# A change to a kernel

A Trainium2 kernel in raw Bass. Each change is traced through the code before it is run; then its result is given, and at the end why.

## The inputs

From the reference program:

~~~python
kernel_name = 'mk_recurrent_d1_jaxref_r4_e008f3'
_drawn_inputs = setup_inputs
def setup_inputs(seed: int=0):
    np.random.seed(seed)
    _w = jnp.asarray
    def _L0_attn_setup():
        import jax, jax.numpy as jnp
        import numpy as np
        D_MODEL = 256
        N_STATE = 256
        def _ssm_scan(A, B_x):
            a = jnp.broadcast_to(A, B_x.shape)
            def combine(c1, c2):
                a1, b1 = c1
                a2, b2 = c2
                return (a1 * a2, a2 * b1 + b2)
            _, h = jax.lax.associative_scan(combine, (a, B_x), axis=1)
            return h
        key = jax.random.key(seed)
        k_x, k_A, k_Bw, k_Bb, k_Cw, k_Cb = jax.random.split(key, 6)
        x = jax.random.normal(k_x, (8, 512, D_MODEL), dtype=jnp.float32)
        log_A = jax.random.normal(k_A, (N_STATE,), dtype=jnp.float32) * 0.1 - 1.0
        bnd_B = 1.0 / np.sqrt(D_MODEL)
        B_w = jax.random.uniform(k_Bw, (N_STATE, D_MODEL), minval=-bnd_B, maxval=bnd_B, dtype=jnp.float32)
        B_b = jax.random.uniform(k_Bb, (N_STATE,), minval=-bnd_B, maxval=bnd_B, dtype=jnp.float32)
        bnd_C = 1.0 / np.sqrt(N_STATE)
        C_w = jax.random.uniform(k_Cw, (D_MODEL, N_STATE), minval=-bnd_C, maxval=bnd_C, dtype=jnp.float32)
        C_b = jax.random.uniform(k_Cb, (D_MODEL,), minval=-bnd_C, maxval=bnd_C, dtype=jnp.float32)
        return {'x': x, 'log_A': log_A, 'B_w': B_w, 'B_b': B_b, 'C_w': C_w, 'C_b': C_b}
    _L0_attn_in = _L0_attn_setup()
    def _L0_ffn_setup():
        import jax, jax.numpy as jnp
        import numpy as np
        B, S, H, I, E, TOP_K = (1, 512, 256, 512, 8, 2)
        key = jax.random.key(seed)
        ks = jax.random.split(key, 6)
        x = jax.random.normal(ks[0], (B, S, H), dtype=jnp.float32)
        Wr = jax.random.normal(ks[1], (H, E), dtype=jnp.float32) * (1.0 / np.sqrt(H))
        br = jnp.zeros((E,), dtype=jnp.float32)
        W1 = jax.random.normal(ks[2], (E, H, I), dtype=jnp.float32) * (1.0 / np.sqrt(H))
        W3 = jax.random.normal(ks[3], (E, H, I), dtype=jnp.float32) * (1.0 / np.sqrt(H))
        W2 = jax.random.normal(ks[4], (E, I, H), dtype=jnp.float32) * (1.0 / np.sqrt(I))
        return {'x': x, 'Wr': Wr, 'br': br, 'W1': W1, 'W3': W3, 'W2': W2}
    _L0_ffn_in = _L0_ffn_setup()
    _d = {'L0_attn_x': _L0_attn_in['x'], 'L0_attn_log_A': _L0_attn_in['log_A'], 'L0_attn_B_w': _L0_attn_in['B_w'], 'L0_attn_B_b': _L0_attn_in['B_b'], 'L0_attn_C_w': _L0_attn_in['C_w'], 'L0_attn_C_b': _L0_attn_in['C_b'], 'L0_ffn_Wr': _L0_ffn_in['Wr'], 'L0_ffn_br': _L0_ffn_in['br'], 'L0_ffn_W1': _L0_ffn_in['W1'], 'L0_ffn_W3': _L0_ffn_in['W3'], 'L0_ffn_W2': _L0_ffn_in['W2']}
    _x0 = _d['L0_attn_x']
    _d['L0_attn_x'] = jax.random.normal(jax.random.fold_in(jax.random.key(seed), 1), (8, 1024, 256), dtype=_x0.dtype)
    del _x0
    return _d
def setup_inputs(seed=0):
    import zlib
    import numpy as np
    out = dict(_drawn_inputs(seed))
    spreads = {'L0_ffn_br': (0.0, 0.293)}
    factors = {'L0_attn_log_A': 64.0, 'L0_attn_B_b': 8.0, 'L0_attn_C_b': 6.491}
    for name, (base, spread) in spreads.items():
        noise = np.random.default_rng([zlib.crc32(name.encode()), seed]).standard_normal(out[name].shape)
        drawn = base * np.exp(spread * noise) if base else spread * noise
        out[name] = jnp.asarray(drawn.astype(out[name].dtype))
    for name, factor in factors.items():
        out[name] = (out[name] * factor).astype(out[name].dtype)
    return out
~~~

## The kernel

This version passes the check below. Parts that the changes do not touch are left out, as marked.

~~~python
from contextlib import ExitStack, contextmanager
import concourse.bass as bass
from concourse import mybir
P = 128
BATCH, SEQ, D = 8, 1024, 256
E, I = 8, 512
N_STATE = 256
EPS = 1e-5
T = BATCH * SEQ
TILES = T // P
CT = 4
CHUNKS = TILES // CT
CW = CT * P
KD = D // P
ROW = D + 2
KI = I // P
KN = N_STATE // P
TW = 2 * P
EXP_TILES = 2 * T // TW + E - 1
SLOT_TILES = EXP_TILES * TW // P
SLOTS = SLOT_TILES * P
PAIRS = 2 * TILES
W_COLS = 2 * KD * I + KI * D
W3_AT, W2_AT = KD * I, 2 * KD * I
W_PARTS = ((0, KD * I), (W3_AT, KD * I), (W2_AT, KI * D))
LO_AT = W2_AT
LN_GROUPS = ((0, 2), (2, 4), (4, 8), (8, 12), (12, 14), (14, 16))
LN_GROUP = [n for n, (a, b) in enumerate(LN_GROUPS) for c in range(a, b)]
XN_HOME = CHUNKS - 2
# ... lines 30 to 42 stand in the diff
        yield n * step + start
def build(nc, x, log_A, B_w, B_b, C_w, C_b, Wr, br, W1, W3, W2, out):
    f32, f32r, bf16, i32 = mybir.dt.float32, mybir.dt.float32r, mybir.dt.bfloat16, mybir.dt.int32
    ALU, ACT, AX = mybir.AluOpType, mybir.ActivationFunctionType, mybir.AxisListType
    x_v = x.rearrange("b (j p) d -> p (b j) d", p=P)
    out_v = out.rearrange("b (j p) d -> p (b j) d", p=P)
    xn_rows = nc.dram_tensor("xn_rows", [T + TW, ROW], f32).ap()
    xn_v = xn_rows[0:T, 0:D].rearrange("(j p) d -> p j d", p=P)
    weights_v = xn_rows[0:T, D:ROW].rearrange("(j p) k -> p j k", p=P)
    y_rows = nc.dram_tensor("y_rows", [T + TW, D], f32).ap()
    y_v = y_rows[0:T, :].rearrange("(j p) d -> p j d", p=P)
    ctx = ExitStack()
    with ctx:
        def sb(name, shape, dt, where=ctx):
            return where.enter_context(nc.sbuf_tensor(name, shape, dt))
        def sem(name):
            return ctx.enter_context(nc.semaphore(name))
        x_sb = sb("x_sb", [P, TILES, D], f32)
        h_sb = sb("h_sb", [P, BATCH * KN * SEQ], f32)
        ident = sb("ident", [P, P], f32)
        token_idx = sb("token_idx", [P, SLOT_TILES], i32)
        choice_of = sb("choice_of", [P, SLOT_TILES], f32)
        new_expert = sb("new_expert", [P, EXP_TILES], i32)
        weights = sb("weights", [P, TILES, 2], f32)
        A_sb = sb("A_sb", [P, KN], f32)
        Bb_sb = sb("Bb_sb", [P, KN], f32)
        with ExitStack() as head:
            xnT = sb("xnT", [P, CHUNKS, KD, CW], f32, head)
            scratch = sb("scratch", [P, 2 * CT * D], f32, head)
            BwT = sb("BwT", [P, KD, N_STATE], f32, head)
            Wr_sb = sb("Wr_sb", [P, KD, E], f32, head)
            Wr_q = sb("Wr_q", [P, KD, Q], f32, head)
            stats = sb("stats", [P, 4, CT, 6], f32, head)
            meanvar = sb("meanvar", [P, CHUNKS, CT, 2], f32, head)
            rstd = sb("rstd", [P, CHUNKS, CT], f32, head)
# ... lines 78 to 86 stand in the diff
            xg = sb("xg", [P, XG_RING, 2, ROW], f32, mid)
            xh = sb("xh", [P, KD * TW], f32r, mid)
            xl = sb("xl", [P, KD * TW], f32r, mid)
            hbuf = sb("hbuf", [P, KI * TW], f32, mid)
            hh = sb("hh", [P, 2, KI * TW], f32r, mid)
            hl = sb("hl", [P, 2, KI * TW], f32r, mid)
            y_sb = sb("y_sb", [P, Y_RING, 2, D], f32, mid)
            y_low = sb("y_low", [P, 2, D], f32, mid)
            w_slot = sb("w_slot", [P, SLOT_TILES], f32, mid)
        with ExitStack() as tail:
            Cw_raw = sb("Cw_raw", [P, KD, N_STATE], f32, tail)
            Cb_raw = sb("Cb_raw", [P, D], f32, tail)
            CwT = sb("CwT", [P, KN * D], f32, tail)
            Cb_rows = sb("Cb_rows", [P, 2 * D], f32r, tail)
            Cb_hi = sb("Cb_hi", [P, D], f32r, tail)
            pick = sb("pick", [P, P], f32r, tail)
            pad_to_weights = sb("pad_to_weights", [P, W_COLS - 2 * KN * D - 4 * D - P], f32, tail)
            yy = sb("yy", [P, CHUNKS, CT * D], f32, tail)
        del pad_to_weights
# ... lines 106 to 112 stand in the diff
            at = cursor[0]
            cursor[0] += cols
            assert cursor[0] <= BATCH * KN * SEQ
            v = h_sb[:, at:at + cols]
            return v if dt == f32 else v.bitcast(dt)
        Bw_raw = xnT[:, CHUNKS - 1, 0, :].rearrange("p (k d) -> p k d", k=KN)
# ... lines 119 to 141 stand in the diff
        bank = [ctx.enter_context(nc.psum_tensor(f"bank{n}", [P, 512], f32)) for n in range(8)]
        ps_logitsT, ps_logits = bank[6], (bank[4], bank[5], bank[7], bank[6])
        ps_rank, ps_count = bank[5], bank[6]
        ps_edges, ps_hist, ps_cum, ps_val = bank[7], bank[5], bank[6], bank[7]
        ps_gate, ps_up, ps_xT, ps_y = (bank[0], bank[1]), (bank[2], bank[3]), bank[4], (bank[5], bank[7])
        x_loaded = [sem(f"x_loaded{c}") for c in range(CHUNKS)]
        small_loaded = sem("small_loaded")
        bw_loaded = sem("bw_loaded")
        xn_stored = [sem(f"xn_stored{b}") for b in range(BATCH)]
        consts_ready = sem("consts_ready")
        pool_step = sem("pool_step")
        A_ready = sem("A_ready")
        BwT_psum, BwT_ready = sem("BwT_psum"), sem("BwT_ready")
        stats_ready, meanvar_ready, root_ready, rstd_ready = sem("stats_ready"), sem("meanvar_ready"), sem("root_ready"), sem("rstd_ready")
        xn_dve_ready, xn_pool_ready, xn_act_ready = sem("xn_dve_ready"), sem("xn_pool_ready"), sem("xn_act_ready")
        xnT_psum, xnT_ready, router_done = sem("xnT_psum"), sem("xnT_ready"), sem("router_done")
        Wr_ready, logitsT_ready, logits_psum = sem("Wr_ready"), sem("logitsT_ready"), sem("logits_psum")
# ... lines 159 to 168 stand in the diff
        raw_loaded = [sem(f"raw_loaded{n}") for n in (1, 3, 2)]
        w_high = [sem(f"w_high{n}") for n in (1, 3, 2)]
        w_low = [sem(f"w_low{n}") for n in (1, 3, 2)]
        xg_loaded = [sem(f"xg_loaded{q}") for q in range(XG_RING)]
        xT_psum, xh_ready, xl_ready = sem("xT_psum"), sem("xh_ready"), sem("xl_ready")
# ... lines 174 to 180 stand in the diff
        CwT_ready, Cb_hi_ready, Cb_ready = sem("CwT_ready"), sem("Cb_hi_ready"), sem("Cb_ready")
        y_loaded = [sem(f"y_loaded{c}") for c in range(CHUNKS)]
        s_psum = sem("s_psum")
        g_ready, u_ready, out_ready = sem("g_ready"), sem("u_ready"), sem("out_ready")
        out_stored = sem("out_stored")
        def h_half(g0, q):
            return h_sb[:, bass.ds(g0 * SEQ, KN * SEQ)].rearrange("p (m s) -> p m s", m=KN)[:, :, q * CW:(q + 1) * CW]
        def wait_apart(eng, semaphore, value):
            eng.wait_ge(semaphore, value)
            eng.sem_inc(waits_passed, 1)
        def w_part(n, low):
            at, cols = W_PARTS[n]
            if n == 2:
                return W_sb[:, 2 * at:2 * (at + cols)].rearrange("p (k s d) -> p k s d", k=KI, s=2)[:, :, low, :]
            return W_sb[:, low * LO_AT + at:low * LO_AT + at + cols]
        def raw_part(n):
            at, cols = W_PARTS[n]
# ... lines 198 to 200 left out
        def _(eng):
# ... lines 202 to 207 left out
            for c in range(CHUNKS):
                wait_xn(c)
                eng.dma_start(xn_v[:, c * CT:(c + 1) * CT, :], xn_of(c)).then_inc(xn_stored[c // 2], 16)
            W_v = (W1.rearrange("e (k p) i -> p e k i", p=P), W3.rearrange("e (k p) i -> p e k i", p=P),
                   W2.rearrange("e (k p) d -> p e k d", p=P))
            def zero_rows():
                eng.wait_ge(zeros_ready, 1)
                for n in range(ZERO_PARTS):
                    j = TILES // ZERO_PARTS
                    eng.dma_start(y_v[:, n * j:(n + 1) * j, :], zeros[:, 0:D].unsqueeze(1).broadcast_to([P, j, D])).then_inc(rows_zeroed, 16)
                for rows in (xn_rows, y_rows):
# ... lines 219 to 233 stand in the diff
            for row in CB_ROWS:
                eng.dma_start(Cb_raw[row:row + 1, :], C_b.rearrange("(a n) -> a n", a=1)).then_inc(c_loaded, 16)
            eng.wait_ge(tile_done, EXP_TILES)
            for q in range(Y_RING):
                eng.wait_ge(y_stored[q], 32 * len(range(q, EXP_TILES, Y_RING)))
# ... lines 239 to 243 left out
            for n in range(2):
                at = (CHUNKS - 1) * CT + n * CT // 2
                eng.wait_ge(out_ready, 2 * CHUNKS - 1 + n)
                eng.dma_start(out_v[:, at:at + CT // 2, :], x_sb[:, at:at + CT // 2, :]).then_inc(out_stored, 16)
            eng.wait_ge(out_stored, 16 * (CHUNKS + 1))
        @block.gpsimd
        def _(eng):
            done = [0]
            def link(ins):
# ... lines 253 to 273 stand in the diff
                wait_apart(eng, rstd_ready, LN_GROUP[c] + 1)
                for t in POOL_TILES:
# ... lines 276 to 282 stand in the diff
            tile_no = iota_f[:, 0:EXP_TILES]
            link(eng.tensor_scalar(pool_t, tile_no, starts[:, 1:2], None, ALU.is_equal))
            for e in range(2, E):
                link(eng.tensor_scalar(pool_u, tile_no, starts[:, e:e + 1], float(e), ALU.is_equal, ALU.mult))
# ... lines 287 to 293 stand in the diff
                                           in_offset=bass.IndirectOffsetOnAxis(ap=token_idx[:, 2 * i + t:2 * i + t + 1], axis=0))\
                       .then_inc(xg_loaded[i % XG_RING], 16)
            def scatter(i):
                wait_apart(eng, y_ready, i + 1)
                if i:
                    eng.wait_ge(y_stored[(i - 1) % Y_RING], 32 * ((i - 1) // Y_RING + 1))
                for t in range(2):
                    eng.indirect_dma_start(out=y_rows,
                                           out_offset=bass.IndirectOffsetOnAxis(ap=token_idx[:, 2 * i + t:2 * i + t + 1], axis=0),
                                           in_=y_sb[:, i % Y_RING, t, :], in_offset=None, bounds_check=T + TW - 1, oob_is_err=True,
                                           compute_op=ALU.add)\
                       .then_inc(y_stored[i % Y_RING], 16)
            eng.wait_ge(tables_ready, 1)
# ... lines 307 to 313 stand in the diff
            for i in range(EXP_TILES):
                if i + XG_RING < EXP_TILES:
                    wait_apart(eng, slot_weighed, i + 1)
                    gather(i + XG_RING)
                scatter(i)
        @block.scalar
        def _(eng):
# ... lines 321 to 324 left out
            eng.dma_start(br_sb[:, :], br.rearrange("(a e) -> a e", a=1).broadcast_to([P, E])).then_inc(small_loaded, 16)
            def keep_xnT(c):
                eng.wait_ge(xnT_psum, c + 1)
                for k in range(KD):
                    last = eng.activation(xnT[:, c, k, :], bank[c % 2 * 2 + k][:, :], ACT.Copy)
                last.then_inc(xnT_ready, 1)
            def keep_logits(g):
# ... lines 332 to 334 left out
                eng.activation(logitsT[:, g % 2 * CW:(g % 2 + 1) * CW], ps_logitsT[:, :], ACT.Copy).then_inc(logitsT_ready, 1)
            def take_root(n):
                a, b = LN_GROUPS[n]
                eng.wait_ge(meanvar_ready, n + 1)
                eng.activation(root[:, a * CT:b * CT].rearrange("p (c t) -> p c t", t=CT), meanvar[:, a:b, :, 1], ACT.Sqrt,
                               bias=eps_sb[:, :]).then_inc(root_ready, 1)
            def scale_xn(c):
                eng.wait_ge(rstd_ready, LN_GROUP[c] + 1)
                for t in ACT_TILES:
                    last = eng.activation(xn_of(c)[:, t, :], x_sb[:, c * CT + t, :], ACT.Identity,
                                          scale=rstd[:, c, t:t + 1], bias=shift[:, c, t:t + 1])
# ... lines 346 to 349 left out
            eng.activation(BwT[:, :, :], bank[5][:, :].rearrange("p (k n) -> p k n", k=KD), ACT.Copy).then_inc(BwT_ready, 1)
            eng.wait_ge(small_loaded, 64)
            eng.activation(Wr_q[:, :, 0:E], Wr_sb[:, :, :], ACT.Copy).then_inc(Wr_ready, 1)
# ... lines 353 to 357 left out
                    take_root(LN_GROUP[c + 1])
                if c >= 7 and c % 4 == 3:
                    keep_logits(c // 4 - 1)
            keep_xnT(CHUNKS - 1)
# ... lines 362 to 368 stand in the diff
            for c in range(BX_BEFORE):
                if c == 2:
                    eng.wait_ge(top2_ready, 1)
                    eng.activation(weights[:, :, 1], m2, ACT.Exp).then_inc(ratio_ready, 1)
                if c == 3:
                    eng.activation(A_sb[:, :], A_sb[:, :], ACT.Sigmoid).then_inc(A_ready, 1)
                    eng.wait_ge(weights_ready, 1)
# ... lines 376 to 403 stand in the diff
                return eng.value_load(new_expert[0:1, bass.ds(i, 1)], min_val=0, max_val=E - 1)
            def high_if(e, n):
# ... lines 406 to 423 stand in the diff
            def silu(i, n):
                if not isinstance(i, int) or i:
                    eng.wait_ge(hl_ready, 2 * i + (n - 1))
                eng.wait_ge(gate_psum, 2 * i + (n + 1))
# ... lines 428 to 431 left out
            def keep_y_low(i):
                eng.wait_ge(slot_weighed, i + 1)
                for t in range(2):
                    eng.activation(y_low[:, t, :], ps_y[t][:, D:2 * D], ACT.Identity, scale=w_slot[:, bass.ds(2 * i + t, 1)]).then_inc(y_low_ready, 1)
# ... lines 436 to 475 left out
            eng.wait_ge(tile_done, EXP_TILES)
# ... lines 477 to 481 left out
        def _(eng):
            done = [0]
            def link(ins, between=lambda: None):
                done[0] += 1
                ins.then_inc(dve_step, 1)
                between()
                eng.wait_ge(dve_step, done[0])
# ... lines 489 to 498 left out
            def invert_root(n, a, b, between):
                mean, var = meanvar[:, a:b, :, 0], meanvar[:, a:b, :, 1]
                r0, t0, t1 = (v[:, at + a * CT:at + b * CT].rearrange("p (c t) -> p c t", t=CT)
# ... lines 502 to 508 left out
                eng.scalar_tensor_tensor(out=shift[:, a:b, :], in0=mean, scalar=-1.0, in1=r, op0=ALU.mult, op1=ALU.mult).then_inc(rstd_ready, 1)
# ... lines 510 to 528 left out
            def tiles(v):
# ... lines 530 to 535 left out
            eng.wait_ge(xn_stored[BATCH - 1], 32)
# ... lines 537 to 553 left out
            eng.tensor_tensor(m2, m2, m1, ALU.subtract).then_inc(top2_ready, 1)
# ... lines 555 to 559 left out
            eng.tensor_tensor(w2, w2, w1, ALU.subtract).then_inc(weights_ready, 1)
# ... lines 561 to 572 left out
            link(eng.tensor_scalar(base, starts, float(TW), None, ALU.mult))
            eng.tensor_tensor(T3, T3, per_expert(base), ALU.add)
            link(eng.tensor_tensor(T0, T0, per_expert(base), ALU.add))
            eng.tensor_tensor(T1, T1, T3, ALU.mult).then_inc(slots_ready, 1)
            link(eng.tensor_tensor(T2, T2, T3, ALU.mult))
            by_choice = slot.rearrange("p (j k) -> p j k", k=2)
            eng.tensor_reduce(by_choice[:, :, 0], T1, AX.X, ALU.add)
            link(eng.tensor_reduce(by_choice[:, :, 1], T2, AX.X, ALU.add))
            def halves(value, value_i, part, lo, hi):
                link(eng.tensor_copy(value_i, value))
                link(eng.tensor_single_scalar(part, value_i, P - 1, ALU.bitwise_and))
                link(eng.tensor_copy(lo, part))
                link(eng.tensor_single_scalar(part, value_i, 7, ALU.logical_shift_right))
                link(eng.tensor_copy(hi, part))
            halves(slot, slot_i, part_i, slot_lo, slot_hi)
# ... lines 588 to 629 stand in the diff
                return eng.value_load(new_expert[0:1, bass.ds(i, 1)], min_val=0, max_val=E - 1)
            def low_if(e, n):
                with eng.If(e > 0):
                    eng.wait_ge(w_high[n], e + 1)
                    low(n)
            def x_low(i, q):
                eng.wait_ge(xh_ready, i + 1)
                eng.tensor_tensor(xl[:, :], ps_xT[:, :], xh[:, :].bitcast(f32), ALU.subtract).then_inc(xl_ready, 1)
                for t in range(2):
                    at = bass.ds(2 * i + t, 1)
                    last = eng.scalar_tensor_tensor(out=w_slot[:, at], in0=xg[:, q, t, D + 1:D + 2], scalar=choice_of[:, at],
                                                    in1=xg[:, q, t, D:D + 1], op0=ALU.mult, op1=ALU.add)
                last.then_inc(slot_weighed, 1)
            def mul_up(i, n):
# ... lines 644 to 646 left out
                eng.tensor_tensor(half, half, ps_up[n][:, :], ALU.mult).then_inc(h_ready, 1)
            def h_low(i, r, n):
                cols = slice(n * 512, (n + 1) * 512)
                eng.wait_ge(hh_ready, 2 * i + (n + 1))
                eng.tensor_tensor(hl[:, r, cols], hbuf[:, cols], hh[:, r, cols].bitcast(f32), ALU.subtract).then_inc(hl_ready, 1)
# ... lines 652 to 659 left out
            def expert_step(i, n, stored=None, w2=True, gate=True, xT=True):
# ... lines 661 to 672 left out
                if xT:
                    x_low(i + 2, (n + 2) % XG_RING)
                h_low(i + 1, 1 - r, 0)
                if xT:
                    low_if(e_next, 1)
                h_low(i + 1, 1 - r, 1)
# ... lines 679 to 684 stand in the diff
            expert_step(-1, 3, w2=False)
            eng.wait_ge(A_ready, 1)
            eng.wait_ge(bx_ready, 2 * CHUNKS)
            def step_and_scan(i0, n, **how):
                expert_step(i0 + n, n, **how)
                h_b = h_sb[:, bass.ds(i0 * (KN * SEQ // 4), KN * SEQ)]
                at = n * CW
                if n % 2:
                    eng.wait_ge(scan_done, i0 + n)
                eng.tensor_tensor_scan(h_b[:, at:at + CW], A_sb[:, n // 2:n // 2 + 1].broadcast_to([P, CW]),
                                       h_b[:, at:at + CW], h_b[:, at - 1:at] if n % 2 else 0.0,
                                       ALU.mult, ALU.add).then_inc(scan_done, 1)
# ... lines 697 to 710 left out
            eng.wait_ge(dve_step, done[0])
# ... lines 712 to 718 left out
            for n in range(2):
                eng.tensor_tensor(Cb_rows[low, n * D:(n + 1) * D], Cb_raw[low, :], Cb_hi[low, :].bitcast(f32), ALU.subtract).then_inc(Cb_ready, 1)
            def apply(c):
                eng.wait_ge(g_ready, c + 1)
                for n, b in enumerate(S_BANKS[c % len(S_BANKS)]):
                    two = yy[:, c, n * 512:(n + 1) * 512]
                    eng.wait_ge(s_psum, 2 * c + n + 1)
                    eng.tensor_tensor(two, two, bank[b][:, :], ALU.mult).then_inc(u_ready, 1)
            def add_x(c, n):
                eng.wait_ge(u_ready, 2 * c + n + 1)
                x_g = x_sb[:, c * CT + n * CT // 2:c * CT + (n + 1) * CT // 2, :].rearrange("p t d -> p (t d)")
                eng.tensor_tensor(x_g, yy[:, c, n * 512:(n + 1) * 512], x_g, ALU.add).then_inc(out_ready, 1)
# ... lines 731 to 738 left out
        def _(eng):
# ... lines 740 to 764 left out
            def transpose_logits(g):
                eng.wait_ge(logitsT_ready, g + 1)
                for t in range(CT):
                    at = g % 2 * CW + t * P
# ... lines 769 to 782 left out
            def make_bx(c, q, reused, between=lambda n: None):
                for m in range(KN):
                    if reused:
                        eng.wait_ge(bx_ready, 2 * c + m - 3)
                    for k in range(KD):
                        last = eng.matmul(bank[2 * q + m][:, :], BwT[:, k, m * P:(m + 1) * P],
                                          xnT[:, bass.ds(c, 1), k, :].rearrange("p a c -> p (a c)"), start=k == 0, stop=k == KD - 1)
                        if k < KD - 1:
                            between(m * KD + k)
                    last.then_inc(bx_psum, 1)
                    between(m * KD + KD - 1)
            for c in range(3):
                make_bx(c, c % 2, c >= 2)
            eng.wait_ge(top2_ready, 1)
            eng.matmul(ps_rank[:, :], before, tab[3], start=True, stop=True)
            eng.matmul(ps_count[:, :], ones, tab[3], start=True, stop=True).then_inc(rank_psum, 1)
            for c in range(3, 5):
                make_bx(c, c % 2, True)
            eng.wait_ge(slots_ready, 1)
# ... lines 802 to 834 stand in the diff
                    for t in range(2):
                        last = eng.transpose(ps_xT[:, k * TW + t * P:k * TW + (t + 1) * P], xg[:, r, t, k * P:(k + 1) * P], ident[:, :])
                last.then_inc(xT_psum, 1)
            def product(o, w_at, done):
                for m in range(KI):
                    part = o[m // 2][:, m % 2 * TW:(m % 2 + 1) * TW]
                    for k in range(KD):
                        at = w_at + k * I + m * P
                        high, low = W_sb[:, at:at + P], W_sb[:, LO_AT + at:LO_AT + at + P]
# ... lines 844 to 846 left out
                        last = eng.matmul(part, high, x_l, start=False, stop=k == KD - 1)
                    if m % 2:
                        last.then_inc(done, 1)
# ... lines 850 to 859 left out
            def down(i, r, first=False, last=False):
                if last:
                    eng.wait_ge(hl_ready, 2 * i + 2)
                    eng.wait_ge(w_low[2], E)
# ... lines 864 to 867 left out
                for t in range(2):
                    for k in range(KI):
                        at = 2 * (W2_AT + k * D)
# ... lines 871 to 901 left out
            eng.wait_ge(scan_done, 4 * BATCH)
# ... lines 903 to 916 left out
            for c in range(CHUNKS):
                if c == 2:
                    eng.wait_ge(y_ready, EXP_TILES)
# ... lines 920 to 935 left out
~~~

## The check

Each version is built for the chip and then run in the instruction-level simulator with its race detector on. The run must end, and the outputs must be finite and agree with the reference within bounds. A version can fail by a data race, a semaphore race, a deadlock, NaN or inf, wrong values, a read of memory that it has not written, or a refusal by the build. The simulator fills memory that was never written with NaN and refuses most reads of bytes that still belong to an earlier tile. The race detector takes semaphore waits and drains, with what follows from them, as order. Queue order serves between TensorE's matmuls and transposes, except in the row-tile case below; on another engine it does not order a compute instruction's write after an earlier compute instruction's read, whatever the distance. It also counts as data races, when nothing orders them, two engines on one PSUM bank and 32-partition quadrant, reads included; two matmuls from different row tiles of one tiling mode into one bank and quadrant; and two Pool instructions in which different Q7 cores both read or both write the same 16 partitions, the cores being counted from each operand's start partition. A wait on an engine's compute instruction covers its earlier compute instructions. Most reads of SBUF or PSUM bytes last written under another tensor's name are refused, padding included.

## Change 1, to the kernel above

~~~diff
--- before.py
+++ after.py
@@ -30,13 +30,13 @@
 DVE_TILES, POOL_TILES, ACT_TILES = (0,), (1,), (2, 3)
 Q = 32
 LOWEST = -3.0e38
-XG_RING, Y_RING, OH_RING = 4, 2, 8
+XG_RING, Y_RING, OH_RING = 4, 2, 3
 CB_ROWS = (0, 32)
 S_BANKS = ((0, 1), (2, 3), (4, 6), (5, 7))
-BX_BEFORE = 8
 ZERO_PARTS = 4
-BX_PAIRS = PAIRS // (CHUNKS - BX_BEFORE)
-ACT_PAIRS = (5, 13)
+BX_BEFORE, BX_AFTER = 7, 12
+BATCH_TILES = 4
+BATCHES = TILES // BATCH_TILES
 @contextmanager
 def loop(eng, start, end, step):
     with eng.Fori(0, (end - start) // step) as n:
@@ -78,9 +78,7 @@
             shift = sb("shift", [P, CHUNKS, CT], f32, head)
             br_sb = sb("br_sb", [P, E], f32, head)
             eps_sb = sb("eps_sb", [P, 1], f32, head)
-            distance = sb("distance", [P, 2, SLOT_TILES], bf16, head)
-            minus_val = sb("minus_val", [P, 1], f32, head)
-            zero_bf = sb("zero_bf", [P, SLOT_TILES], bf16, head)
+            zero_bf = sb("zero_bf", [P, 2 * SLOT_TILES], bf16, head)
         with ExitStack() as mid:
             raw = sb("raw", [P, W_COLS], f32, mid)
             W_sb = sb("W_sb", [P, 2 * W_COLS], f32r, mid)
@@ -106,7 +104,7 @@
         def xn_of(c):
             part = h_sb[:, c * CT * D:(c + 1) * CT * D] if c < XN_HOME else scratch[:, (c - XN_HOME) * CT * D:(c - XN_HOME + 1) * CT * D]
             return part.rearrange("p (t d) -> p t d", t=CT)
-        zeros = xnT[:, 3, 0, 0:ROW]
+        zeros = xnT[:, 2, 0, 0:ROW]
         tab = [scratch[:, n * 512:(n + 1) * 512] for n in range(4)]
         cursor = [(BATCH - 1) * KN * SEQ]
         def late(cols, dt=f32):
@@ -119,23 +117,31 @@
         root, newton = xnT[:, CHUNKS - 1, 1, 0:TILES], xnT[:, CHUNKS - 1, 1, TILES:3 * TILES]
         before = late(P)
         ones = late(P)
-        iota_bf = late(SLOT_TILES // 2, bf16)
+        iota_two = late(SLOT_TILES, bf16)
         iota_f = late(SLOT_TILES)
-        token_val = late(2)
+        token_val, edge_step = late(1), late(1)
         rank_desc = late(E)
         slot = tab[3][:, 2 * SLOT_TILES:2 * SLOT_TILES + PAIRS]
-        slot_lo, slot_hi = late(PAIRS), late(PAIRS)
+        slot_lo, slot_hi = late(PAIRS // 2, bf16), late(PAIRS // 2, bf16)
         m1, m2 = late(TILES), late(TILES)
         key = tab[3][:, 512 - TILES:512]
         total, tiles_of, ends, starts, base = late(E), late(E), late(E), late(E), late(E)
         total_i = late(E, i32)
-        edge, edge_lo, edge_hi = late(4), late(4), late(4)
+        edge, edge_lo, edge_hi = late(4), late(2, bf16), late(2, bf16)
         edge_i, edge_part = late(4, i32), late(4, i32)
-        logitsT = h_sb[:, cursor[0]:cursor[0] + 2 * CW]
-        L_ring = late(OH_RING * P // 2, bf16).rearrange("p (r c) -> p r c", r=OH_RING)
-        R_ring = late(OH_RING * SLOT_TILES // 2, bf16).rearrange("p (r c) -> p r c", r=OH_RING)
+        logitsT = late(2 * CW)
+        def one_hot_places(flat, tiles, cols):
+            return flat[:, 0:tiles * 2 * cols].rearrange("p (n c k) -> p n c k", n=tiles, k=2)
+        edge_L = one_hot_places(logitsT[:, 0:CW].bitcast(bf16), 2, P)
+        edge_R = one_hot_places(logitsT[:, CW:2 * CW].bitcast(bf16), 2, SLOT_TILES) if 2 * SLOT_TILES <= CW else None
+        rings = xnT[:, 3:BX_BEFORE, :, :].rearrange("p c k n -> p (c k n)").bitcast(bf16)
+        L_cols, R_cols = 2 * BATCH_TILES * P, 2 * BATCH_TILES * SLOT_TILES
+        L_ring = [one_hot_places(rings[:, r * L_cols:(r + 1) * L_cols], BATCH_TILES, P) for r in range(OH_RING)]
+        R_ring = [one_hot_places(rings[:, OH_RING * L_cols + r * R_cols:OH_RING * L_cols + (r + 1) * R_cols], BATCH_TILES, SLOT_TILES)
+                  for r in range(OH_RING)]
         wide = [tab[1 + n // 3][:, (n % 3) * SLOT_TILES:(n % 3 + 1) * SLOT_TILES] for n in range(8)]
-        hist, cum, val, t0, t1, t2 = wide[0], wide[1], wide[2], wide[3], wide[4], wide[5]
+        hist, cum, val, t0, token_step = wide[0], wide[1], wide[2], wide[3], wide[4]
+        trash = hist
         t0_i, t1_i = wide[6].bitcast(i32), wide[7].bitcast(i32)
         slot_i, part_i = t0_i[:, 0:PAIRS], t1_i[:, 0:PAIRS]
         pool_u, pool_t, pool_v = (tab[0][:, n * SLOT_TILES:n * SLOT_TILES + EXP_TILES] for n in range(3))
@@ -159,10 +165,9 @@
         dve_step, waits_passed = sem("dve_step"), sem("waits_passed")
         top2_ready, rank_psum, slots_ready = sem("top2_ready"), sem("rank_psum"), sem("slots_ready")
         ratio_ready, weights_ready, w_stored = sem("ratio_ready"), sem("weights_ready"), sem("w_stored")
-        zeros_ready, rows_zeroed, trash_ready = sem("zeros_ready"), sem("rows_zeroed"), sem("trash_ready")
+        zeros_ready, rows_zeroed, token_step_ready = sem("zeros_ready"), sem("rows_zeroed"), sem("token_step_ready")
         edges_psum, edges_ready = sem("edges_psum"), sem("edges_ready")
-        hist_psum, hist_ready, cum_psum, cum_used = sem("hist_psum"), sem("hist_ready"), sem("cum_psum"), sem("cum_used")
-        onehot_act_ready, near_ready = sem("onehot_act_ready"), sem("near_ready")
+        hist_psum, hist_ready, cum_psum, cum_ready = sem("hist_psum"), sem("hist_ready"), sem("cum_psum"), sem("cum_ready")
         onehot_ready, onehot_used, table_psum, tables_ready = sem("onehot_ready"), sem("onehot_used"), sem("table_psum"), sem("tables_ready")
         tiles_ready = sem("tiles_ready")
         bx_psum, bx_ready = sem("bx_psum"), sem("bx_ready")
@@ -174,7 +179,7 @@
         gate_psum, up_psum, silu_ready, h_ready = sem("gate_psum"), sem("up_psum"), sem("silu_ready"), sem("h_ready")
         hh_ready, hl_ready = sem("hh_ready"), sem("hl_ready")
         tile_done, y_low_ready, y_ready = sem("tile_done"), sem("y_low_ready"), sem("y_ready")
-        slot_weighed = sem("slot_weighed")
+        slot_weighed, choice_ready = sem("slot_weighed"), sem("choice_ready")
         y_stored = [sem(f"y_stored{q}") for q in range(Y_RING)]
         scan_done = sem("scan_done")
         c_loaded, rows_cleared, CwT_psum = sem("c_loaded"), sem("rows_cleared"), sem("CwT_psum")
@@ -219,15 +224,16 @@
                     cols = rows.shape[1]
                     eng.dma_start(rows[T:T + TW, :].rearrange("(t p) d -> p t d", p=P),
                                   zeros[:, 0:cols].unsqueeze(1).broadcast_to([P, 2, cols])).then_inc(rows_zeroed, 16)
-            eng.wait_ge(bx_psum, 2 * 3)
+            eng.wait_ge(bx_psum, 2 * 2)
             for e in range(E):
                 for n, (at, cols) in enumerate(W_PARTS):
                     if e:
                         eng.wait_ge(w_low[n], e)
+                    elif n == 2:
+                        zero_rows()
+                        eng.wait_ge(rows_zeroed, 16 * (ZERO_PARTS + 2))
                     k = W_v[n].shape[2]
                     eng.dma_start(raw[:, at:at + cols].rearrange("p (k i) -> p k i", k=k), W_v[n][:, e, :, :]).then_inc(raw_loaded[n], 16)
-                if e == 0:
-                    zero_rows()
             for n in range(3):
                 eng.wait_ge(w_low[n], E)
             eng.dma_start(Cw_raw[:, :, :], C_w.rearrange("(k p) n -> p k n", p=P)).then_inc(c_loaded, 16)
@@ -253,21 +259,22 @@
                 done[0] += 1
                 ins.then_inc(pool_step, 1)
                 eng.wait_ge(pool_step, done[0])
-            for m in (ident, before):
+            for m in (ident, before, edge_step):
                 eng.memset(m[:, :], 0.0 if m is ident else 1.0).then_inc(pool_step, 1)
             eng.memset(ones, 1.0)
             eng.memset(eps_sb[:, :], EPS)
             eng.memset(zero_bf[:, :], 0.0)
             eng.memset(Wr_q[:, :, :], 0.0)
-            eng.iota(iota_bf, [[1, SLOT_TILES]], base=0, channel_multiplier=0, allow_small_or_imprecise_dtypes=True)
+            eng.iota(iota_two, [[1, SLOT_TILES], [0, 2]], base=0, channel_multiplier=0, allow_small_or_imprecise_dtypes=True)
             eng.iota(iota_f, [[1, SLOT_TILES]], base=0, channel_multiplier=0, allow_small_or_imprecise_dtypes=True)
-            eng.iota(token_val, [[P, 2]], base=1, channel_multiplier=1, allow_small_or_imprecise_dtypes=True)
-            eng.iota(minus_val[:, :], [[0, 1]], base=-1 - P, channel_multiplier=-1, allow_small_or_imprecise_dtypes=True)
+            eng.iota(token_val, [[0, 1]], base=1, channel_multiplier=1, allow_small_or_imprecise_dtypes=True)
             eng.iota(rank_desc, [[-1, E]], base=E, channel_multiplier=0, allow_small_or_imprecise_dtypes=True)
-            done[0] += 2
+            done[0] += 3
             eng.wait_ge(pool_step, done[0])
             eng.affine_select(out=ident[:, :], in_=ident[:, :], compare_op=ALU.not_equal, fill=1.0, base=0,
                               pattern=[[-1, P]], channel_multiplier=1)
+            eng.affine_select(out=edge_step, in_=edge_step, compare_op=ALU.is_gt, fill=1.0 - TILES, base=P - E,
+                              pattern=[[0, 1]], channel_multiplier=-1)
             eng.affine_select(out=before, in_=before, compare_op=ALU.is_gt, fill=0.0, base=0,
                               pattern=[[1, P]], channel_multiplier=-1).then_inc(consts_ready, 1)
             for c in range(CHUNKS):
@@ -276,7 +283,7 @@
                     last = eng.tensor_scalar(xn_of(c)[:, t, :], x_sb[:, c * CT + t, :], meanvar[:, c, t, 0:1], rstd[:, c, t:t + 1],
                                              ALU.subtract, ALU.mult)
                 last.then_inc(xn_pool_ready, 1)
-            eng.wait_ge(bx_psum, 2 * 4)
+            eng.wait_ge(bx_psum, 2 * 3)
             eng.memset(zeros, 0.0).then_inc(zeros_ready, 1)
             eng.wait_ge(slots_ready, 1)
             eng.wait_ge(edges_psum, 1)
@@ -287,7 +294,10 @@
                 link(eng.tensor_tensor(pool_t, pool_t, pool_u, ALU.add))
             eng.tensor_copy(new_expert[:, :], pool_t).then_inc(tiles_ready, 1)
             eng.wait_ge(cum_psum, 1)
-            eng.iota(hist, [[0, EXP_TILES], [P, 2]], base=T, channel_multiplier=1, allow_small_or_imprecise_dtypes=True).then_inc(trash_ready, 1)
+            link(eng.iota(trash, [[0, EXP_TILES], [P, 2]], base=T, channel_multiplier=1, allow_small_or_imprecise_dtypes=True))
+            wait_apart(eng, cum_ready, 1)
+            link(eng.tensor_scalar(token_step, cum, float(P), -1.0, ALU.mult, ALU.add))
+            eng.tensor_tensor(token_step, token_step, trash, ALU.subtract).then_inc(token_step_ready, 1)
             def gather(i):
                 for t in range(2):
                     eng.indirect_dma_start(out=xg[:, i % XG_RING, t, :], out_offset=None, in_=xn_rows,
@@ -307,7 +317,7 @@
             for b in range(BATCH):
                 eng.wait_ge(xn_stored[b], 32)
             eng.wait_ge(rows_zeroed, 16 * (ZERO_PARTS + 2))
-            eng.wait_ge(bx_psum, 2 * CHUNKS)
+            eng.wait_ge(bx_psum, 2 * BX_AFTER)
             eng.wait_ge(w_stored, 16)
             for i in range(XG_RING):
                 gather(i)
@@ -362,7 +372,7 @@
             keep_logits(CHUNKS // 4 - 1)
             def keep_bx(c0, q, m):
                 eng.wait_ge(bx_psum, 2 * (c0 + q) + m + 1)
-                if isinstance(c0, int) and q == m == 0 and c0 < XN_HOME:
+                if q == m == 0 and c0 < XN_HOME:
                     eng.wait_ge(xn_stored[c0 // 2], 32)
                 eng.activation(h_half(c0, q)[:, m, :], bank[2 * q + m][:, :], ACT.Identity,
                                bias=Bb_sb[:, m:m + 1]).then_inc(bx_ready, 1)
@@ -376,28 +386,9 @@
                     eng.dma_start(weights_v, weights[:, :, :], allow_slow_non_contiguous=True).then_inc(w_stored, 16)
                 for m in range(KN):
                     keep_bx(c // 2 * 2, c % 2, m)
-            def one_hots(s, k):
-                r, n = ACT_PAIRS[k] % OH_RING, s * BX_PAIRS + ACT_PAIRS[k]
-                eng.wait_ge(onehot_used, n + 1)
-                for v, value in ((0, slot_lo), (1, slot_hi)):
-                    last = eng.activation(distance[:, v, :], iota_bf, ACT.Abs, bias=value[:, bass.ds(n, 1)], scale=-1.0)
-                last.then_inc(near_ready, 1)
-                eng.wait_ge(near_ready, s * len(ACT_PAIRS) + k + 1)
-                eng.activation(L_ring[:, r, :], distance[:, 0, 0:P], ACT.Relu, bias=token_val[:, 1:2], scale=minus_val[:, :])
-                eng.activation(R_ring[:, r, :], distance[:, 1, :], ACT.Relu, bias=ones[:, 0:1], scale=-1.0).then_inc(onehot_act_ready, 1)
-            def one_hots_and_bx(c0, q, keep=True):
+            for c in range(BX_BEFORE, BX_AFTER):
                 for m in range(KN):
-                    for k, at in enumerate(ACT_PAIRS):
-                        if at * KN // BX_PAIRS == m:
-                            one_hots(c0 + (q - BX_BEFORE), k)
-                    if keep:
-                        keep_bx(c0, q, m)
-            for b in range(BX_BEFORE // 2, BATCH):
-                eng.wait_ge(xn_stored[b], 32)
-            eng.wait_ge(hist_ready, 1)
-            with loop(eng, BX_BEFORE, CHUNKS - 2, 2) as c0:
-                for q in range(2):
-                    one_hots_and_bx(c0, q)
+                    keep_bx(c // 2 * 2, c % 2, m)
             def high(n):
                 eng.activation(w_part(n, 0), raw_part(n), ACT.Copy).then_inc(w_high[n], 1)
             def next_expert(i):
@@ -406,18 +397,16 @@
                 with eng.If(e > 0):
                     eng.wait_ge(raw_loaded[n], e * 16 + 16)
                     high(n)
-            for q in range(2):
-                one_hots_and_bx(CHUNKS - 2, q, keep=False)
-            eng.wait_ge(bx_psum, 2 * 9)
-            eng.wait_ge(rows_zeroed, 16 * (ZERO_PARTS + 2))
+            eng.wait_ge(table_psum, 1)
             for n in range(3):
                 eng.wait_ge(raw_loaded[n], 16)
                 high(n)
-            eng.wait_ge(tables_ready, 1)
-            eng.wait_ge(tiles_ready, 1)
-            for q in range(2):
+            for c in range(BX_AFTER, CHUNKS):
+                if c == CHUNKS - 2:
+                    eng.wait_ge(tables_ready, 1)
+                    eng.wait_ge(tiles_ready, 1)
                 for m in range(KN):
-                    keep_bx(CHUNKS - 2, q, m)
+                    keep_bx(c // 2 * 2, c % 2, m)
             def x_high(i):
                 eng.wait_ge(xT_psum, i + 1)
                 eng.activation(xh[:, :], ps_xT[:, :], ACT.Copy).then_inc(xh_ready, 1)
@@ -588,42 +577,42 @@
             eng.wait_ge(edges_psum, 1)
             link(eng.tensor_copy(edge, ps_edges[:, :].rearrange("p (g c) -> p g c", g=4)[:, :, 0]))
             halves(edge, edge_i, edge_part, edge_lo, edge_hi)
-            def one_hots(r, lo, hi, v, sem_ready):
-                if v is None:
-                    eng.tensor_scalar(L_ring[:, r, :], iota_bf[:, 0:P], lo, None, ALU.is_equal)
-                else:
-                    eng.tensor_scalar(L_ring[:, r, :], iota_bf[:, 0:P], lo, v, ALU.is_equal, ALU.mult)
-                eng.tensor_scalar(R_ring[:, r, :], iota_bf, hi, None, ALU.is_equal).then_inc(sem_ready, 1)
-            for g in range(4):
-                one_hots(g, edge_lo[:, g:g + 1], edge_hi[:, g:g + 1], None, edges_ready)
+            def one_hots(out, index, tiles, cols):
+                iota = iota_two[:, 0:2 * cols].rearrange("p (c k) -> p c k", k=2).unsqueeze(1).broadcast_to([P, tiles, cols, 2])
+                two = index.rearrange("p (n k) -> p n k", k=2).unsqueeze(2).broadcast_to([P, tiles, cols, 2])
+                return eng.tensor_tensor(out, iota, two, ALU.is_equal)
+            def batch(b):
+                r, at = b % OH_RING, slice(b * 2 * BATCH_TILES, (b + 1) * 2 * BATCH_TILES)
+                if b >= OH_RING:
+                    eng.wait_ge(onehot_used, b - OH_RING + 1)
+                def compare_hi():
+                    one_hots(R_ring[r], slot_hi[:, at], BATCH_TILES, SLOT_TILES)
+                link(one_hots(L_ring[r], slot_lo[:, at], BATCH_TILES, P), compare_hi)
+                flat = L_ring[r].rearrange("p n c k -> p (n c k)")
+                eng.tensor_scalar(flat, flat, token_val, None, ALU.mult).then_inc(onehot_ready, 1)
+            def edge_tiles():
+                one_hots(edge_R, edge_hi, 2, SLOT_TILES)
+            link(one_hots(edge_L, edge_lo, 2, P), edge_tiles)
+            last_edges = edge_L[:, 1, :, 1]
+            eng.tensor_scalar(last_edges, last_edges, edge_step, None, ALU.mult).then_inc(edges_ready, 1)
             eng.wait_ge(hist_psum, 1)
             eng.tensor_copy(hist, ps_hist[:, 0:SLOT_TILES]).then_inc(hist_ready, 1)
+            batch(0)
             eng.wait_ge(cum_psum, 1)
             link(eng.tensor_tensor_scan(t0, ones[:, 0:1].broadcast_to([P, SLOT_TILES]), ps_cum[:, SLOT_TILES:2 * SLOT_TILES], 0.0, ALU.mult, ALU.add))
             link(eng.tensor_tensor(t0, t0, ps_cum[:, SLOT_TILES:2 * SLOT_TILES], ALU.subtract))
-            link(eng.tensor_tensor(cum, t0, ps_cum[:, 0:SLOT_TILES], ALU.add))
-            with eng.Fori(0, PAIRS // BX_PAIRS) as s:
-                for at in range(BX_PAIRS):
-                    if at not in ACT_PAIRS:
-                        n, r = s * BX_PAIRS + at, at % OH_RING
-                        eng.wait_ge(onehot_used, n + 1)
-                        one_hots(r, slot_lo[:, bass.ds(n, 1)], slot_hi[:, bass.ds(n, 1)], token_val[:, r % 2:r % 2 + 1], onehot_ready)
+            eng.tensor_tensor(cum, t0, ps_cum[:, 0:SLOT_TILES], ALU.add).then_inc(cum_ready, 1)
+            for b in range(1, BATCHES):
+                batch(b)
+            eng.wait_ge(token_step_ready, 1)
             eng.wait_ge(table_psum, 1)
-            link(eng.tensor_copy(val, ps_val[:, 0:SLOT_TILES]))
-            link(eng.tensor_scalar(t0_i, val, -1.0, 0.0, ALU.add, ALU.max))
-            eng.wait_ge(trash_ready, 1)
-            eng.scalar_tensor_tensor(out=hist, in0=val, scalar=1.0, in1=hist, op0=ALU.is_lt, op1=ALU.mult)
-            eng.tensor_scalar(val, val, 1.0, None, ALU.is_ge)
-            link(eng.tensor_single_scalar(t1_i, t0_i, P - 1, ALU.bitwise_and))
-            link(eng.tensor_copy(t0, t1_i))
-            link(eng.tensor_single_scalar(t1_i, t0_i, 7, ALU.logical_shift_right))
-            eng.tensor_copy(choice_of[:, :], t1_i)
-            link(eng.tensor_copy(t0_i, cum))
-            link(eng.tensor_single_scalar(t1_i, t0_i, TILES - 1, ALU.bitwise_and))
-            link(eng.tensor_copy(t2, t1_i))
-            link(eng.scalar_tensor_tensor(out=t0, in0=t2, scalar=float(P), in1=t0, op0=ALU.mult, op1=ALU.add))
-            link(eng.tensor_tensor(val, t0, val, ALU.mult))
-            eng.tensor_tensor(token_idx[:, :], val, hist, ALU.add).then_inc(tables_ready, 1)
+            first, second = ps_val[:, 0:SLOT_TILES], ps_val[:, SLOT_TILES:2 * SLOT_TILES]
+            link(eng.tensor_copy(val, first))
+            link(eng.tensor_tensor(val, val, second, ALU.add))
+            link(eng.scalar_tensor_tensor(out=t0, in0=val, scalar=1.0, in1=token_step, op0=ALU.is_ge, op1=ALU.mult))
+            link(eng.tensor_tensor(val, val, trash, ALU.add))
+            eng.tensor_tensor(token_idx[:, :], t0, val, ALU.add).then_inc(tables_ready, 1)
+            eng.tensor_scalar(choice_of[:, :], second, 1.0, None, ALU.is_ge).then_inc(choice_ready, 1)
             def low(n):
                 eng.tensor_tensor(w_part(n, 1), raw_part(n), w_part(n, 0).bitcast(f32), ALU.subtract).then_inc(w_low[n], 1)
             def next_expert(i):
@@ -679,6 +668,7 @@
             for n in range(2):
                 eng.wait_ge(w_high[n], 1)
                 low(n)
+            eng.wait_ge(choice_ready, 1)
             x_low(0, 0)
             eng.wait_ge(w_high[2], 1)
             low(2)
@@ -802,33 +792,33 @@
             for g in range(4):
                 last = eng.transpose(ps_edges[:, g * P:(g + 1) * P], tab[0][:, g * P:(g + 1) * P], ident[:, :])
             last.then_inc(edges_psum, 1)
-            for c in range(5, 7):
+            for c in range(5, BX_BEFORE):
                 make_bx(c, c % 2, True)
-            eng.wait_ge(edges_ready, 4)
+            eng.wait_ge(edges_ready, 1)
             for g in range(4):
-                last = eng.matmul(ps_hist[:, 0:SLOT_TILES], L_ring[:, g, :], R_ring[:, g, :], start=g == 0, stop=g == 3)
+                last = eng.matmul(ps_hist[:, 0:SLOT_TILES], edge_L[:, g // 2, :, g % 2], edge_R[:, g // 2, :, g % 2], start=g == 0, stop=g == 3)
             last.then_inc(hist_psum, 1)
+            eng.matmul(ps_val[:, 0:2 * SLOT_TILES], zero_bf[:, 0:P], zero_bf[:, :], start=True, stop=False)
             eng.wait_ge(hist_ready, 1)
             eng.matmul(ps_cum[:, 0:SLOT_TILES], before, hist, start=True, stop=False)
             eng.matmul(ps_cum[:, 0:SLOT_TILES], ident[:, :], hist, start=False, stop=True)
             eng.matmul(ps_cum[:, SLOT_TILES:2 * SLOT_TILES], ones, hist, start=True, stop=True).then_inc(cum_psum, 1)
-            eng.matmul(ps_val[:, 0:SLOT_TILES], zero_bf[:, 0:P], zero_bf[:, :], start=True, stop=False).then_inc(onehot_used, OH_RING)
-            make_bx(7, 1, True)
-            def invert(s, at):
-                by_act = sum(a < at for a in ACT_PAIRS)
-                if at in ACT_PAIRS:
-                    eng.wait_ge(onehot_act_ready, s * len(ACT_PAIRS) + by_act + 1)
-                else:
-                    eng.wait_ge(onehot_ready, s * (BX_PAIRS - len(ACT_PAIRS)) + at - by_act + 1)
-                eng.matmul(ps_val[:, 0:SLOT_TILES], L_ring[:, at % OH_RING, :], R_ring[:, at % OH_RING, :],
-                           start=False, stop=False).then_inc(onehot_used, 1)
-            with eng.Fori(0, (CHUNKS - BX_BEFORE) // 2) as s:
-                for q in range(2):
-                    def some_pairs(n):
-                        for k in range(BX_PAIRS // 4):
-                            invert(s * 2 + q, n * (BX_PAIRS // 4) + k)
-                    make_bx(s * 2 + (BX_BEFORE + q), q, True, between=some_pairs)
-            eng.matmul(ps_val[:, 0:SLOT_TILES], zero_bf[:, 0:P], zero_bf[:, :], start=False, stop=True).then_inc(table_psum, 1)
+            def invert(b):
+                eng.wait_ge(onehot_ready, b + 1)
+                for n in range(BATCH_TILES):
+                    for k in range(2):
+                        last = eng.matmul(ps_val[:, k * SLOT_TILES:(k + 1) * SLOT_TILES], L_ring[b % OH_RING][:, n, :, k],
+                                          R_ring[b % OH_RING][:, n, :, k], start=False, stop=False)
+                last.then_inc(onehot_used, 1)
+            for c in range(BX_BEFORE, BX_AFTER):
+                def some_batches(n):
+                    at, of = (c - BX_BEFORE) * KN * KD + n, (BX_AFTER - BX_BEFORE) * KN * KD
+                    for b in range(at * BATCHES // of, (at + 1) * BATCHES // of):
+                        invert(b)
+                make_bx(c, c % 2, True, between=some_batches)
+            eng.matmul(ps_val[:, 0:2 * SLOT_TILES], zero_bf[:, 0:P], zero_bf[:, :], start=False, stop=True).then_inc(table_psum, 1)
+            for c in range(BX_AFTER, CHUNKS):
+                make_bx(c, c % 2, True)
             def transpose_x(r, loaded):
                 eng.wait_ge(xg_loaded[r], loaded)
                 for k in range(KD):
~~~

### Trace

1. The diff in order:
   - Constants: `OH_RING` 8→3, `BX_BEFORE` 7, `BX_AFTER` 12, `BATCH_TILES` 4, so `BATCHES` is 16.
   - Head tensors: `distance` and `minus_val` go; `zero_bf` widens to 284 bf16.
   - `zeros` moves from xnT chunk 3 to chunk 2.
   - `late` area: `iota_two`, `edge_step`, bf16 `slot_lo/hi` and `edge_lo/hi`, `logitsT`. The one-hot rings move into xnT chunks 3..6, and `token_step` and `trash` appear.
   - Semaphores: `token_step_ready`, `cum_ready` and `choice_ready` are new.
   - SP: raw loads of parts 0 and 1 precede `zero_rows`, part 2 follows it.
   - Pool: builds `edge_step` and `token_step`; the wait before gathers becomes `2 * BX_AFTER`.
   - ACT: its one-hots go and its bias copies are unrolled.
   - DVE: batched one-hots and a shorter table finish.
   - PE: two-column `ps_val` and `invert(b)` between bx matmuls.

2. Sizes. TILES is 64, EXP_TILES is 64+7=71, SLOT_TILES is 142, PAIRS is 128. The late words are 128+128+142+142+1+1+8+64+64+128+40+8+4+2+2+4+4+1024 = 1894, against 16384-14336 = 2048. The rings take 3*(1024+1136) = 6480 bf16 out of 4*1024*2 = 8192. `edge_R` needs 568 of 1024 bf16. The head shrinks. All fit.

3. What lies over xnT? Chunks are 1024 words. `raw` is 3072 words, chunks 0..2, one part per chunk. `W_sb` is words 3072..9216, chunks 3..8. `xg` ends at 11280, 16 words into chunk 11. `xh`, `xl` and the rest follow.

4. Can SP overwrite a live chunk? It waits `bx_psum, 2 * 2`, so chunks 0 and 1 are consumed, then loads parts 0 and 1. Part 2 lands on `zeros` in chunk 2; before it stand `zero_rows()` and `eng.wait_ge(rows_zeroed, 16 * (ZERO_PARTS + 2))`, the full count of all six DMAs. The Trainium skill's DMA page says only the full increment means the data has landed. Pool's memset of `zeros` waits `bx_psum, 2 * 3`, past make_bx(2). This closes.

5. Can DVE's ring write meet PE's reads of chunks 3..6? `batch(0)` follows `eng.wait_ge(hist_psum, 1)`, and the hist matmuls come after make_bx(5) and make_bx(6) on PE. Slot reuse: batch 3 waits `onehot_used` 1, batch 9 waits 7, batch 15 waits 13, each one past the index of the batch last in that slot. No stale slot is overwritten.

6. Does `invert` cover all batches? The calls run at=0..19 with of=20: at=0 gives range(0,0), at=1 gives range(0,1), at=10 gives range(8,8), at=19 gives range(15,16). All sixteen appear in order. PE's wait `onehot_ready, b + 1` needs DVE at batch b, which needs only invert(b-3). DVE stops between batch 0 and batch 1 for `cum_psum`, which PE reaches from `hist_ready` before any invert. make_bx(7) needs `bx_ready` 11, chunk 5's copy. No cycle.

7. ACT's order: chunks 0..6, 7..11, then `table_psum`, `high`, chunks 12..15. PE's make_bx(12) needs `bx_ready` 21 (chunk 10) and make_bx(14) needs 25 (chunk 12), which ACT copies after `high`. `high(2)` needs `raw_loaded[2]`, reached from `bx_psum` 6 alone. It runs on. `table_psum` covers make_bx(11) and every ring read, so W_sb over chunks 3..8 is free; the dropped `rows_zeroed` wait is replaced by SP's order, since `zeros` no longer lies under W_sb.

8. Do copies of chunks 14 and 15 destroy live tables? Late words belong to batch 7. ACT waits `tables_ready` and `tiles_ready` first; these cover DVE's and Pool's last reads, and PE's were done by `table_psum`. For c=8, 10 and 12, `q == m == 0` gives the `xn_stored` wait. Closed.

9. Gathers: `bx_psum` 24 means chunks 0..11 are consumed, and xg ends in chunk 11. `xl` reaches chunk 12, but it follows `xT_psum`, issued after make_bx(15). Ordered.

10. PSUM bank 7: the edge reads precede `edges_ready`, which PE waits for before the zero matmul. That matmul has start=True over 284 columns, and later halves use start=False, so they add onto set bits, as the PSUM rule in the Trainium skill states. DVE reads banks 5 and 6 while PE works in 7 and 0..3. The late read of `second` for `choice_of` could meet `down` into ps_y bank 7. Before `x_low(0, 0)` stands `eng.wait_ge(choice_ready, 1)`, and the first expert products need xl. The collision is excluded.

11. Operands. `one_hots` uses three free dims per operand: iota [0,4],[2,cols],[1,2]; index [2,4],[0,cols],[1,2]. The skill's 3-D tensor_tensor pattern holds these. Values up to 142 and weights 1..128 and -63 are exact in bf16. The strided L and R columns step along the free dimension, legal for PE. DVE takes one PSUM input per instruction. The in-place scaling waits through `link`, with the R comparison issued between.

12. Is the new arithmetic right? For a taken slot, val is p+1 and token_step is cum*128-1-trash, so the sum is cum*128+p; for an empty one it is trash. `choice_of` is second>=1. Formerly cum was masked with 63; now the last tile's edge has weight -63, so each expert sums to 0. `edge_step` is 1 where 120-p > 0, else -63, and scales group 3 only: indices 504..511. That needs the table to be tile-major with eight experts inside. The lines building T0 are left out; a layout of 8 logits per tile fits, and the `P - E` base fits exactly. Order of edges does not matter to the histogram. Padding slots after a reset are empty, hence trash.

13. Pool writes `trash` over hist after `cum_psum`, and `token_step` after `cum_ready`; the links order its own steps. DVE rewrites `t0` after `token_step_ready`, which follows the cum instruction that read it. The three counted pool_step increments match `done[0] += 3`, and `edge_step` is selected after that wait. DVE reads it after `edges_psum`. Its visibility rests on PE's own wait for the constants, in lines left out.

14. Weighing: no fault is met on a printed line. The riskiest access is ring and weight reuse of xnT, closed by `hist_psum`, `onehot_used` and `table_psum`; the remaining doubt is the tile-major edge order. The forecast is that the version passes.

Verdict before the run: it passes the check (chance of passing: 83 in 100).

### Result

The version passed the check. It also gave the right result on a Trainium2 chip.

## Why change 1 passed

A near version failed with a data race:

~~~text
RaceCondition: Single-core race (core 0)
READ(choice_of) without proper synchronization with prior op WRITE(choice_of) which is DVE instruction #288, but this READ is only synchronized with DVE instructions through #287.
Prior Instruction I-2754 : DVE TensorScalarPtr out=[dt.float32@choice_of_set:[[142, 128], [1, 142]]] in=[dt.float32@bank7_set+142:[[512, 128], [1, 142]], 1] op0=AluOpType.is_ge reverse0=False op1=AluOpType.bypass reverse1=False apply_transpose=False is_tensor_scalar_addr=False is_scalar_tensor_tensor=False is_tensor_tensor_scan=False negate_second_output=False 
[cut]
~~~

From that version to this one (the hunks that bear on the fault; 4 others are left out):

~~~diff
--- before.py
+++ after.py
@@ -180,5 +180,5 @@
         hh_ready, hl_ready = sem("hh_ready"), sem("hl_ready")
         tile_done, y_low_ready, y_ready = sem("tile_done"), sem("y_low_ready"), sem("y_ready")
-        slot_weighed = sem("slot_weighed")
+        slot_weighed, choice_ready = sem("slot_weighed"), sem("choice_ready")
         y_stored = [sem(f"y_stored{q}") for q in range(Y_RING)]
         scan_done = sem("scan_done")
@@ -608,5 +613,5 @@
             link(eng.tensor_tensor(val, val, trash, ALU.add))
             eng.tensor_tensor(token_idx[:, :], t0, val, ALU.add).then_inc(tables_ready, 1)
-            eng.tensor_scalar(choice_of[:, :], second, 1.0, None, ALU.is_ge)
+            eng.tensor_scalar(choice_of[:, :], second, 1.0, None, ALU.is_ge).then_inc(choice_ready, 1)
             def low(n):
                 eng.tensor_tensor(w_part(n, 1), raw_part(n), w_part(n, 0).bitcast(f32), ALU.subtract).then_inc(w_low[n], 1)
@@ -664,4 +669,5 @@
                 eng.wait_ge(w_high[n], 1)
                 low(n)
+            eng.wait_ge(choice_ready, 1)
             x_low(0, 0)
             eng.wait_ge(w_high[2], 1)
~~~

The fragile access is a read-after-write on one engine. The change writes `choice_of` last, one instruction after the `token_idx` add that raises `tables_ready`. `x_low` then reads `choice_of[:, at]` as the per-partition scalar of its `scalar_tensor_tensor`, also on DVE.

In the near version that write raised nothing. The chain from `tables_ready` through the gathers, `xg_loaded`, `xT_psum` and `xh_ready` to `x_low` covers the `token_idx` add and what DVE issued before it, but not the next instruction. The message agrees: the write is #288, the read is ordered only through #287. It prints the writer; that the reader is `x_low` follows from the code, where nothing else printed reads `choice_of`.

Here the write has `.then_inc(choice_ready, 1)` and `eng.wait_ge(choice_ready, 1)` precedes `x_low(0, 0)`; every later `x_low` follows it in the queue.

In the earlier kernel `choice_of` was written before several `link` waits, which covered it.

The rule is the check's: on DVE only semaphore waits and drains, with what follows from them, order a write before a read. The Trainium skill's VectorE page also says that the pipeline flush after each op, which it calls DRAIN, does not make a same-engine read-after-write safe, though one intervening DVE op removed the measured staleness. Several stand between here, and no run of the near version on the chip is given, so harm there is not shown.

The trace in hindsight. The forecast was right. Step 10 decided it in part: it quoted `eng.wait_ge(choice_ready, 1)`, but used it only to exclude a meeting of DVE and PE on bank 7. The SBUF read of `choice_of` in `x_low`, the race the near version hit, was never raised. Step 12's tile-major edge order was inferred with the lines building T0 left out, and step 13 left `edge_step`'s visibility to DVE on waits not printed; the pass settles both for the check, and the right result on the chip agrees.

To carry over. When a result table is written after the instruction whose semaphore announces the tables, check that its own reader, even one on the same engine, stands behind a wait that covers that later write, or a drain, and not only behind the earlier announcement.
